# A change to a kernel

A Trainium2 kernel in raw Bass. Each change is traced through the code before it is run; then its result is given, and at the end why.

## The inputs

From the reference program:

~~~python
kernel_name = 'mk_decoder_postln_d2_seqx_r8_80f535'
~~~

The reference program's inputs, by name, type and shape:

~~~text
x: float32 [16, 256, 128]
ctx_768: float32 [16, 64, 96]
L0_attn_norm_w: float32 [128]
L0_attn_norm_b: float32 [128]
L0_attn_in_proj_w: float32 [128, 512]
L0_attn_conv_w: float32 [256, 1, 4]
L0_attn_conv_b: float32 [256]
L0_attn_x_proj_w: float32 [256, 288]
L0_attn_dt_proj_w: float32 [256, 256]
L0_attn_dt_proj_b: float32 [256]
L0_attn_A_log: float32 [256, 16]
L0_attn_D_param: float32 [256]
L0_attn_out_proj_w: float32 [256, 128]
L0_xattn_w_q: float32 [128, 1024]
L0_xattn_w_kv: float32 [96, 2048]
L0_xattn_w_out: float32 [1024, 128]
L0_xattn_b_out: float32 [128]
L0_ffn_switch_w: float32 [128, 8]
L0_ffn_switch_b: float32 [8]
L0_ffn_w1: float32 [8, 128, 512]
L0_ffn_b1: float32 [8, 512]
L0_ffn_w2: float32 [8, 512, 128]
L0_ffn_b2: float32 [8, 128]
L1_attn_WQ_w: float32 [128, 128]
L1_attn_WQ_b: float32 [128]
L1_attn_WK_w: float32 [128, 128]
L1_attn_WK_b: float32 [128]
L1_attn_WV_w: float32 [128, 128]
L1_attn_WV_b: float32 [128]
L1_attn_Wo_w: float32 [128, 128]
L1_attn_Wo_b: float32 [128]
L1_xattn_ln1_g: float32 [128]
L1_xattn_ln1_b: float32 [128]
L1_xattn_ln2_g: float32 [96]
L1_xattn_ln2_b: float32 [96]
L1_xattn_Wq: float32 [128, 128]
L1_xattn_bq: float32 [128]
L1_xattn_Wk: float32 [96, 128]
L1_xattn_bk: float32 [128]
L1_xattn_Wv: float32 [96, 128]
L1_xattn_bv: float32 [128]
L1_xattn_Wo: float32 [128, 128]
L1_xattn_bo: float32 [128]
L1_ffn_w_gate: float32 [512, 128]
L1_ffn_w_up: float32 [512, 128]
L1_ffn_w_down: float32 [128, 512]
~~~

## The kernel

This version passes the check below. Parts that the changes do not touch are left out, as marked.

~~~python
import numpy as np
import concourse.bass as bass
from concourse import mybir
from concourse.alu_op_type import AluOpType as ALU
from contextlib import ExitStack
F32 = mybir.dt.float32
BF16 = mybir.dt.bfloat16
ACT = mybir.ActivationFunctionType
AX = mybir.AxisListType
P = 128
B, T, D = 16, 256, 128
NTILE = B * T // P
# ... lines 13 to 31 left out
class Steps:
    def __init__(self, stage, name, names, ahead=0):
        self.sem, self.names, self.next, self.ahead = stage.sem(name), list(names), 0, ahead
        self.apart = stage.apart()
    def step(self, name):
        assert self.names[self.next] == name, (self.names[self.next], name)
        self.next = (self.next + 1) % len(self.names)
        return 1
    def at(self, name, u):
        return (u + self.ahead) * len(self.names) + self.names.index(name) + 1
    def begin(self, eng):
        eng.sem_inc(self.sem, self.ahead * len(self.names))
def wait(eng, steps, name, u):
    if isinstance(u, int) and u < 0:
        return
    eng.wait_ge(steps.sem, steps.at(name, u))
# ... lines 48 to 77 left out
def layer_norm_stats(dve, u, src, stats, mv, own):
    n = src.shape[1]
    for t in range(n):
        i = dve.bn_stats(stats[:, t, :], src[:, t, :])
    i.then_inc(own.sem, own.step("stats"))
    wait_apart(dve, own, "stats", u)
    for t in range(n):
        i = dve.bn_aggr(mv[:, t, :], stats[:, t, :])
    i.then_inc(own.sem, own.step("aggr"))
    wait(dve, own, "aggr", u)
    dve.tensor_scalar_add(mv[:, :, 1], mv[:, :, 1], EPS).then_inc(own.sem, own.step("var"))
def layer_norm_out(dve, u, src, mv, rstd, out, own, pool_s, name, stored=None):
    wait(dve, pool_s, "rstd", u)
    if stored is not None and not (isinstance(u, int) and u < 1):
        dve.wait_ge(stored, 16 * u)
    for t in range(src.shape[1]):
        i = dve.tensor_scalar(out[:, t, :], src[:, t, :], mv[:, t, 0:1], rstd[:, t:t + 1], ALU.subtract, ALU.mult)
    i.then_inc(own.sem, own.step(name))
def power_of_var(pool, u, rstd, mv, half_neg, dve_s, own):
    wait(pool, dve_s, "var", u)
    pool.tensor_tensor(rstd[:], mv[:, :, 1], half_neg[:].broadcast_to(list(rstd.shape)),
                       ALU.pow).then_inc(own.sem, own.step("rstd"))
# ... lines 100 to 103 left out
def mamba_stage(nc, x_in, x_out, w):
    DI, DS, DC = 256, 16, 4
    H = DI // P
    UB = 2
    N = UB * T
    NT = N // P
    U = B // UB
    x_in = x_in.rearrange("(u b) (j p) d -> u p (b j) d", b=UB, p=P)
    x_out = x_out.rearrange("(u b) (j p) d -> u p (b j) d", b=UB, p=P)
    with Stage(nc, "mb") as s:
# ... lines 114 to 126 left out
        half_neg = s.sb("half_neg", [P, 1])
        xt = [s.sb(f"xt{k}", [P, NT, D]) for k in range(2)]
        xn = s.sb("xn", [P, NT, D])
# ... lines 130 to 132 left out
        mv = s.sb("mv", [P, NT, 2])
        rstd = s.sb("rstd", [P, NT])
# ... lines 135 to 137 left out
        xb = [s.sb(f"xb{k}", [P, H, N]) for k in range(2)]
# ... lines 139 to 157 left out
        xo = s.sb("xo", [P, NT, D])
# ... lines 159 to 163 left out
        x_ld = [s.sem(f"x_ld{k}") for k in range(2)]
# ... lines 165 to 180 left out
        act_b = Steps(s, "act_b", ["dA0", "dA1"] + sum(
            [([f"dA{n + 2}"] if n + 2 < DS else []) + [f"cs{n}"] for n in ns], []), 1)
        dve_b = Steps(s, "dve_b", ["dBx0"] + sum(
            [([f"dBx{n + 1}"] if n + 1 < DS else []) + [f"h{n}"] for n in ns], []), 1)
# ... lines 185 to 208 left out
                sp.sem_inc(sp_s.sem, sp_s.step("stored"))
# ... lines 210 to 220 left out
        def _(pe):
# ... lines 222 to 230 left out
            def step(u, k, front, states, tail):
# ... lines 232 to 261 left out
                def turn():
                    wait(pe, dve_f, "xn", u)
                    wait(pe, act_f, "rel1", u - 1)
                    for t in range(NT):
                        m = pe.transpose(wk[0][:, t * P:(t + 1) * P], xn[:, t, :], ident[:])
                    m.then_inc(pe_f.sem, pe_f.step("xT"))
# ... lines 268 to 297 left out
        def _(sc):
            A = nc.scalar.activation
# ... lines 300 to 362 left out
        def _(dve):
# ... lines 364 to 371 left out
            def step(u, k, front, states, tail):
# ... lines 373 to 403 left out
                def residual():
                    wait(dve, pe_t, "out", uc)
                    dve.wait_ge(xr_ld, 16 * uc + 16)
                    wait(dve, dve_t, "xo", uc - 1)
                    V.scalar_tensor_tensor(r[:].rearrange("p t d -> p (t d)"), xr[:].rearrange("p t d -> p (t d)"),
                                           2.0, wk[1][:], ALU.mult, ALU.add).then_inc(dve_t.sem, dve_t.step("r"))
# ... lines 410 to 474 left out
            def step(u, k, front, states, tail):
                ub, uc = u - 1, u - 2
                def state(n):
                    wait(pool, dve_b, f"h{n}", ub)
                    wait(pool, act_b, f"cs{n}", ub)
                    ring_wait(pool, pe_b, "y", n - R, ub)
                    row = cs[n % R][:].unsqueeze(1).broadcast_to([P, H, N])
                    nc.gpsimd.tensor_tensor(g[n % R][:], h[n % R][:], row,
                                            ALU.mult).then_inc(pool_b.sem, pool_b.step(f"g{n}"))
                between(pool, u, k, states, state, [
                    (0, front, lambda: power_of_var(pool, u, rstd, mv, half_neg, dve_f, pool_f)),
                    (4, tail, lambda: power_of_var(pool, uc, orstd, omv, half_neg, dve_t, pool_t))])
# ... lines 487 to 489 left out
def load_count(u, k):
    return 16 * (u // 2) + 16 if isinstance(u, int) else 8 * u + 16 - 8 * k
def xattn0_stage(nc, x_in, x_out, w):
    NH, DH, DC, S = 16, 64, 96, 64
    PAIRS = NH // 2
    SCALE = DH ** -0.5
    NT = T // P
    U = B
    x_in = x_in.rearrange("u (j p) d -> u p j d", p=P)
    x_out = x_out.rearrange("u (j p) d -> u p j d", p=P)
    with Stage(nc, "xa") as s:
# ... lines 501 to 510 left out
        half_neg = s.sb("half_neg", [P, 1])
        xt = [s.sb(f"xt{k}", [P, NT, D]) for k in range(2)]
        cu = [s.sb(f"cu{k}", [DC, S]) for k in range(2)]
        xb = [s.sb(f"xb{k}", [P, NT, D]) for k in range(2)]
        xT = s.sb("xT", [P, T])
# ... lines 516 to 523 left out
        mv = s.sb("mv", [P, NT, 2])
        rstd = s.sb("rstd", [P, NT])
        xo = s.sb("xo", [P, NT, D])
# ... lines 527 to 531 left out
        x_ld = [s.sem(f"x_ld{k}") for k in range(2)]
# ... lines 533 to 538 left out
        sp_c = Steps(s, "sp_c", ["stored"], 1)
        pe_a = Steps(s, "pe_a", ["V", "xT"], 1)
        act_a = Steps(s, "act_a", ["V", "xT"], 1)
        pool_a = Steps(s, "pool_a", ["xb"], 1)
        pe_b = Steps(s, "pe_b", ["S0", "S1"], 1)
        act_b = Steps(s, "act_b", ["exp0", "exp1"], 1)
        dve_b = Steps(s, "dve_b", ["max0", "sub0", "max1", "sub1", "sum0", "rec0", "sum1", "rec1"], 1)
        pool_b = Steps(s, "pool_b", ["norm0", "norm1"], 1)
        pe_c = Steps(s, "pe_c", ["T0", "T1", "out"], 1)
        act_c = Steps(s, "act_c", ["T0", "T1"], 1)
        dve_c = Steps(s, "dve_c", ["r", "stats", "aggr", "var", "xo"], 1)
        pool_c = Steps(s, "pool_c", ["rstd"], 1)
# ... lines 551 to 569 left out
                sp.sem_inc(sp_c.sem, sp_c.step("stored"))
            loads_ahead(sp, U, load, store)
        @block.tensor
        def _(pe):
# ... lines 574 to 600 left out
            def step(u, k, in_a, in_b, in_c):
# ... lines 602 to 612 left out
                def scores(q):
                    if q == 0:
                        wait(pe, act_a, "xT", ub)
                    wait(pe, dve_b, f"sub{q}", ub - 1)
                    for c in range(2):
                        m = pe.matmul(sps[q][:, 8 * c:8 * c + 8, :], xT[:, q * P:(q + 1) * P],
                                      kall[:, ub, 8 * c:8 * c + 8, :], start=True, stop=True)
                    m.then_inc(pe_b.sem, pe_b.step(f"S{q}"))
# ... lines 621 to 647 left out
                    m.then_inc(pe_a.sem, pe_a.step("xT"))
# ... lines 649 to 678 left out
                    nc.scalar.activation(xT[:], xps[:, 0:T], ACT.Copy).then_inc(act_a.sem, act_a.step("xT"))
# ... lines 680 to 728 left out
            def step(u, k, in_a, in_b, in_c):
                ub, kb, uc = u - 1, 1 - k, u - 2
                if in_b:
                    for q in range(NT):
                        wait(pool, dve_b, f"rec{q}", ub)
                        nc.gpsimd.tensor_tensor(e[kb][q][:], e[kb][q][:],
                                                rc[:, q, :].unsqueeze(2).broadcast_to([P, NH, S]),
                                                ALU.mult).then_inc(pool_b.sem, pool_b.step(f"norm{q}"))
                if in_c:
                    power_of_var(pool, uc, rstd, mv, half_neg, dve_c, pool_c)
                if in_a:
                    pool.wait_ge(x_ld[k], load_count(u, k))
                    wait(pool, pe_a, "xT", u)
                    wait(pool, dve_c, "r", u - 2)
                    nc.gpsimd.tensor_tensor(xb[k][:], xt[k][:], bias[:].unsqueeze(1).broadcast_to([P, NT, D]),
                                            ALU.add).then_inc(pool_a.sem, pool_a.step("xb"))
            three_deep(pool, U, step)
def switch_stage(nc, x_in, x_out, w):
    E, F = 8, 512
    FC = F // P
    NT = 4
    U = NTILE // NT
# ... lines 751 to 758 left out
    with Stage(nc, "ff") as s:
# ... lines 760 to 763 left out
        earlier = s.sb("earlier", [P, 2, P], BF16)
# ... lines 765 to 771 left out
        half_neg = s.sb("half_neg", [P, 1])
        zeros = s.sb("zeros", [P, D])
        x = s.sb("x", [P, NTILE, D])
        xt = [s.sb(f"xt{k}", [P, NT, D]) for k in range(2)]
        xT = [s.sb(f"xT{k}", [P, NT * P]) for k in range(2)]
# ... lines 777 to 807 left out
        mv = s.sb("mv", [P, NT, 2])
        rstd = s.sb("rstd", [P, NT])
        xo = s.sb("xo", [P, NT, D])
# ... lines 811 to 817 left out
        x_ld = [s.sem(f"x_ld{k}") for k in range(2)]
# ... lines 819 to 866 left out
            def step(u, k, a, b, c):
                if a:
                    wait(sp, pe_x, "xT", u - 2)
                    sp.dma_start(xs[k][:], sorted_in[u]).then_inc(xs_ld[k], 16)
# ... lines 871 to 877 left out
        def _(pe):
# ... lines 879 to 881 left out
            def turn(u, k):
                pe.wait_ge(x_ld[k], load_count(u, k))
                wait(pe, act_r, "xT", u - 2)
                for t in range(NT):
                    m = pe.transpose(xps[k][:, t * P:(t + 1) * P], xt[k][:, t, :], ident[:])
                m.then_inc(pe_r.sem, pe_r.step("xT"))
# ... lines 888 to 918 left out
                    m.then_inc(pe_x.sem, pe_x.step("xT"))
# ... lines 920 to 938 left out
        def _(sc):
            A = nc.scalar.activation
            for steps in (act_x, act_h, act_y):
                steps.begin(sc)
            def turn(u, k):
                wait(sc, pe_r, "xT", u)
                wait(sc, pe_l, "lg", u - 2)
                A(xT[k][:], xps[k][:], ACT.Copy).then_inc(act_r.sem, act_r.step("xT"))
            two_deep(sc, U, turn, lambda u, k: None)
            wait(sc, dve_p, "sub", 0)
            A(df[:], df[:], ACT.Exp).then_inc(act_p.sem, act_p.step("exp"))
            def step(u, k, in_a, in_b, in_c):
                ub, kb, uc = u - 1, 1 - k, u - 2
                if in_b:
                    for t in range(2):
                        wait(sc, dve_h, f"b{t}", ub)
                        wait(sc, pe_y, f"t{t}", ub - 2)
                        A(g[kb][t][:], hb[t][:], ACT.Gelu_apprx_tanh).then_inc(act_h.sem, act_h.step(f"g{t}"))
                if in_a:
                    wait(sc, pe_x, "xT", u)
                    wait(sc, pe_h, "h1", u - 2)
                    A(xsT[k][:], xps[0][:, 0:2 * P], ACT.Copy).then_inc(act_x.sem, act_x.step("xT"))
                if in_c:
                    wait(sc, pe_y, "t0", uc)
                    wait(sc, pe_y, "y", uc - 1)
                    A(hT[0][:], tps[0][:], ACT.Copy).then_inc(act_y.sem, act_y.step("t0"))
            three_deep(sc, SU, step)
        @block.vector
        def _(dve):
# ... lines 968 to 974 left out
            def keep(u, k):
                dve.wait_ge(x_ld[k], load_count(u, k))
                V.tensor_copy(x[:, bass.ds(u * NT, NT), :], xt[k][:]).then_inc(dve_r.sem, dve_r.step("x"))
            def logits(u, k):
                wait(dve, pe_l, "lg", u)
                V.tensor_tensor(lg[:, bass.ds(u * NT, NT), :], lps[:, 0:NT * E].rearrange("p (t e) -> p t e", e=E),
                                swb[:].unsqueeze(1).broadcast_to([P, NT, E]),
                                ALU.add).then_inc(dve_l.sem, dve_l.step("lg"))
# ... lines 983 to 1010 left out
            done("before", V.tensor_tensor(upto[:], upto[:], tot[:], ALU.subtract))
# ... lines 1012 to 1029 left out
            def step(u, k, in_a, in_b, in_c):
                ub, kb, uc = u - 1, 1 - k, u - 2
                if in_b:
                    ex = [dve.value_load(expert[0:1, bass.ds(2 * ub + t, 1)], min_val=0, max_val=E - 1)
                          for t in range(2)]
                    for t in range(2):
                        wait(dve, pe_h, f"h{t}", ub)
                        wait(dve, act_h, f"g{t}", ub - 1)
                        V.tensor_tensor(hb[t][:], hps[t][:], of_tile(b1, ex[t]),
                                        ALU.add).then_inc(dve_h.sem, dve_h.step(f"b{t}"))
# ... lines 1040 to 1053 left out
            def out(u, k):
                dve.wait_ge(y_ld[k], NT * load_count(u, k))
                wait(dve, dve_o, "xo", u - 1)
# ... lines 1057 to 1066 left out
        def _(pool):
            G = nc.gpsimd
# ... lines 1069 to 1073 left out
            def store(u, k):
                if not isinstance(u, int):
                    pool.wait_ge(ys_st[k], load_count(u - 2, k))
                pool.sem_inc(pool_y.sem, pool_y.step("free"))
                wait(pool, dve_y, "y", u)
                G.dma_start(sorted_out[u], ys[k][:]).then_inc(ys_st[k], 16)
# ... lines 1080 to 1096 left out
def attn_stage(nc, x_in, x_out, w):
    NH, DK, NT, U = 16, 8, T // P, B
    PAIRS, QUADS = NH // 2, NH // 4
    SL = 64
# ... lines 1101 to 1104 left out
    with Stage(nc, "sa") as s:
# ... lines 1106 to 1112 left out
        bo = s.sb("bo", [P, D])
        rcos = s.sb("rcos", [P, NT, 2, DK])
        rsin = s.sb("rsin", [P, NT, 2, DK])
        half_neg = s.sb("half_neg", [P, 1])
        xt = [s.sb(f"xt{k}", [P, NT, D]) for k in range(2)]
        xb = [s.sb(f"xb{k}", [P, NT, D]) for k in range(2)]
        xT = s.sb("xT", [P, T])
        qkv = s.sb("qkv", [P, NT, 3 * D])
        ra = s.sb("ra", [P, 2, NT, NH, DK])
        rb = s.sb("rb", [P, 2, NT, NH, DK])
        dif = s.sb("dif", [P, 2, NT, NH, DK])
        qs = [s.sb(f"qs{k}", [P, NT, NH, SL], BF16) for k in range(2)]
        ks = s.sb("ks", [P, NT, NH, SL], BF16)
        qT = [s.sb(f"qT{k}", [P, PAIRS, T], BF16) for k in range(2)]
        kT = [s.sb(f"kT{k}", [P, PAIRS, 2, T], BF16) for k in range(2)]
        qmT = s.sb("qmT", [P, PAIRS, T], BF16)
# ... lines 1129 to 1133 left out
        an = s.sb("an", [P, NT, NH, DK])
        aT = s.sb("aT", [P, T])
        r = s.sb("r", [P, NT, D])
        stats = s.sb("stats", [P, NT, 6])
        mv = s.sb("mv", [P, NT, 2])
        rstd = s.sb("rstd", [P, NT])
        xo = s.sb("xo", [P, NT, D])
        sps = [s.ps(f"sps{k}", [P, 2, 512]) for k in range(2)]
        mps = s.ps("mps", [P, 2, 512])
        ops = s.ps("ops", [P, QUADS, T])
        mpsb = mps[:].rearrange("p a b -> p (a b)").bitcast(BF16).rearrange("p (a t) -> p a t", t=T)
        w_ld = s.sem("w_ld")
        x_ld = [s.sem(f"x_ld{k}") for k in range(2)]
        st = s.sem("st")
        setup = s.sem("setup")
        pe_a = Steps(s, "pe_a", ["xT", "qkv0", "qkv1", "kT", "qT"], 1)
# ... lines 1150 to 1156 stand in the diff
        act_b = Steps(s, "act_b", ["qmT"] + [f"exp{a}" for a in prs] + ["ots"], 1)
        dve_b = Steps(s, "dve_b", [f"max{a}" for a in prs] + ["m1", "e1", "m2", "e2", "m3", "qmT"], 1)
        sp_c = Steps(s, "sp_c", ["stored"], 1)
        pe_c = Steps(s, "pe_c", ["ot", "aT", "out"], 1)
        act_c = Steps(s, "act_c", ["aT"], 1)
        dve_c = Steps(s, "dve_c", ["rc", "an", "r", "stats", "aggr", "var", "xo"], 1)
        pool_c = Steps(s, "pool_c", ["rstd"], 1)
        block = s.block()
        loads = [(ident, w["ident"]), (identb, w["identb"]), (mask_q, w["mask_q"]), (mask_k, w["mask_k"]),
                 (wqkv, w["wqkv"]), (bqkv, w["bqkv"]), (woT, w["woT"]), (bo, w["bo"]), (rcos, w["rcos"]),
                 (rsin, w["rsin"])]
        LOADED = 16 * len(loads)
        @block.sync
        def _(sp):
            for dst, src in loads:
                sp.dma_start(dst[:], src).then_inc(w_ld, 16)
            sp_c.begin(sp)
            def load(u, k):
                wait(sp, pool_a, "xb", u - 2)
                sp.dma_start(xt[k][:], x_in[u]).then_inc(x_ld[k], 16)
            def store(u):
                wait(sp, dve_c, "xo", u)
                sp.dma_start(x_out[u], xo[:]).then_inc(st, 16)
                sp.wait_ge(st, 16 * u + 16)
                sp.sem_inc(sp_c.sem, sp_c.step("stored"))
            loads_ahead(sp, U, load, store)
        @block.tensor
        def _(pe):
# ... lines 1185 to 1188 left out
            def turn(src):
                for a in range(PAIRS):
                    for t in range(NT):
                        pair = src[:, t, 2 * a:2 * a + 2, :].rearrange("p h s -> p (h s)")
                        m = pe.transpose(mpsb[:, a, t * P:(t + 1) * P], pair, identb[:])
                return m
            def step(u, k, in_a, in_b, in_c):
                ub, kb, uc = u - 1, 1 - k, u - 2
                def maxima(a):
                    if a == 0:
                        wait(pe, dve_a, "qT", ub)
                    wait(pe, act_b, f"exp{PAIRS - 2 + a}", ub - 1) if a < 2 else wait(pe, dve_b, f"max{a - 2}", ub)
                    for hh in range(2):
                        bank = sps[a % 2][:, hh, :]
                        pe.matmul(bank[:, 0:P], qT[kb][:, a, 0:P], kT[kb][:, a, hh, 0:P], start=True, stop=False)
                        pe.matmul(bank[:, 0:P], identb[:], mask_q[:], start=False, stop=True)
                        pe.matmul(bank[:, P:3 * P], qT[kb][:, a, P:T], kT[kb][:, a, hh, :], start=True, stop=False)
                        m = pe.matmul(bank[:, 2 * P:3 * P], identb[:], mask_q[:], start=False, stop=True)
                    m.then_inc(pe_b.sem, pe_b.step(f"M{a}"))
                def scores(a):
                    if a == 0:
                        wait(pe, act_b, "qmT", ub)
                        wait(pe, dve_b, "qmT", ub)
                    wait(pe, dve_b, f"max{PAIRS - 2 + a}", ub) if a < 2 else wait(pe, act_b, f"exp{a - 2}", ub)
                    for hh in range(2):
                        bank = sps[a % 2][:, hh, :]
                        pe.matmul(bank[:, 0:T], kT[kb][:, a, hh, 0:P], qmT[:, a, :], start=True, stop=False)
                        pe.matmul(bank[:, 0:P], identb[:], mask_k[:], start=False, stop=True)
                        pe.matmul(bank[:, T:3 * P], kT[kb][:, a, hh, P:T], qmT[:, a, P:T], start=True, stop=False)
                        m = pe.matmul(bank[:, T:3 * P], identb[:], mask_k[:], start=False, stop=True)
                    m.then_inc(pe_b.sem, pe_b.step(f"S{a}"))
                def values(a):
                    if a == 0:
                        wait(pe, act_b, "ots", ub - 1)
                    wait(pe, act_b, f"exp{a}", ub)
                    for hh in range(2):
                        h = 2 * a + hh
                        out = ops[VS * (h % 4):VS * (h % 4) + VS, h // 4, :]
                        pe.matmul(out, vs[kb][:, 0, h, :], p[a % 2][:, hh, 0:T], start=True, stop=False)
# ... lines 1228 to 1234 stand in the diff
                            m = pe.transpose(mps[:, t, q * P:(q + 1) * P], ots[:, q, t * P:(t + 1) * P], ident[:])
                    m.then_inc(pe_c.sem, pe_c.step("ot"))
                def piece_aT():
                    wait(pe, dve_c, "an", uc)
                    for t in range(NT):
                        m = pe.transpose(mps[:, 0, t * P:(t + 1) * P], an[:, t, :, :].rearrange("p h d -> p (h d)"),
                                         ident[:])
# ... lines 1242 to 1249 stand in the diff
                    m.then_inc(pe_a.sem, pe_a.step("xT"))
                def piece_out():
                    wait(pe, act_c, "aT", uc)
                    for t in range(NT):
                        m = pe.matmul(mps[:, 0, T + t * P:T + (t + 1) * P], aT[:, t * P:(t + 1) * P], woT[:],
                                      start=True, stop=True)
# ... lines 1256 to 1310 stand in the diff
            A = nc.scalar.activation
            for steps in (act_a, act_b, act_c):
                steps.begin(sc)
            def step(u, k, in_a, in_b, in_c):
                ub, kb, uc = u - 1, 1 - k, u - 2
                def weights(a):
# ... lines 1317 to 1326 stand in the diff
                    A(xT[:], mps[:, 1, 0:T], ACT.Copy).then_inc(act_a.sem, act_a.step("xT"))
                if in_b:
# ... lines 1329 to 1336 stand in the diff
                    weights(6), weights(7)
                    wait(sc, pe_b, f"o{PAIRS - 1}", ub)
                    wait(sc, pe_c, "ot", ub - 1)
                    A(ots[:], ops[:], ACT.Copy).then_inc(act_b.sem, act_b.step("ots"))
            three_deep(sc, U, step)
        @block.vector
        def _(dve):
            V = nc.vector
            for steps in (dve_a, dve_b, dve_c):
                steps.begin(dve)
            V.memset(half_neg[:], -0.5)
            V.memset(ks[:], 0.0)
            for k in range(2):
                V.memset(qs[k][:], 0.0)
                V.memset(kT[k][:], 0.0)
# ... lines 1352 to 1354 left out
            V.memset(ks[:, :, :, NPR:NPR + 3], 1.0)
# ... lines 1356 to 1360 left out
            def step(u, k, in_a, in_b, in_c):
# ... lines 1362 to 1364 left out
                def maxima(a):
                    wait(dve, pe_b, f"M{a}", ub)
                    heads = slice(2 * a, 2 * a + 2)
                    V.tensor_reduce(mx[:, 0, heads], sps[a % 2][:, :, 0:P], axis=AX.X, op=ALU.max)
                    done(dve_b, f"max{a}", V.tensor_reduce(mx[:, 1, heads], sps[a % 2][:, :, P:3 * P], axis=AX.X,
                                                           op=ALU.max))
# ... lines 1371 to 1376 left out
                def bias(t):
                    wait(dve, pe_a, f"qkv{t}", u)
                    wait(dve, pool_a, "rope", u - 1)
                    done(dve_a, f"qkv{t}", V.tensor_tensor(qkv[:, t, :], mps[:, 1 - t, 0:3 * D], bqkv[:], ALU.add))
                def parts():
                    wait(dve, pool_a, "rope", u)
                    wait(dve, pe_b, "qmT", u - 2)
                    wait(dve, pe_a, "kT", u - 1)
# ... lines 1385 to 1393 left out
                    done(dve_a, "q2", V.tensor_copy(slot(qs[k], 3, 1, 2), part(dif, 0, 2)))
                    wait(dve, dve_a, "kd1", u)
                    done(dve_a, "k2", V.tensor_copy(slot(ks, 1, 3, 2), part(dif, 1, 2)))
                    wait(dve, dve_a, "q2", u)
                    done(dve_a, "qd2", V.tensor_tensor(part(dif, 0), part(dif, 0), slot(qs[k], 3), ALU.subtract))
                    wait(dve, dve_a, "k2", u)
                    done(dve_a, "kd2", V.tensor_tensor(part(dif, 1), part(dif, 1), slot(ks, 1), ALU.subtract))
                    wait(dve, dve_a, "qd2", u)
                    done(dve_a, "q3", V.tensor_copy(slot(qs[k], 5), part(dif, 0)))
                    wait(dve, dve_a, "kd2", u)
                    done(dve_a, "k3", V.tensor_copy(slot(ks, 2), part(dif, 1)))
                def normalise():
                    wait(dve, pe_c, "ot", uc)
                    heads = mps[:].rearrange("p t (h s) -> p t h s", s=VS)
                    done(dve_c, "rc", V.reciprocal(rc[:], heads[:, :, :, DK]))
                    wait(dve, dve_c, "rc", uc)
                    wait(dve, pe_c, "aT", uc - 1)
                    for t in range(NT):
                        i = V.tensor_tensor(an[:, t], heads[:, t, :, 0:DK],
                                            rc[:, t, :].unsqueeze(2).broadcast_to([P, NH, DK]), ALU.mult)
                    done(dve_c, "an", i)
                def residual():
                    wait(dve, pe_c, "out", uc)
                    wait(dve, dve_c, "xo", uc - 1)
                    done(dve_c, "r", V.tensor_tensor(r[:], xb[k][:],
# ... lines 1419 to 1437 stand in the diff
                        wait(dve, dve_b, f"m{n + 1}", ub)
                        done(dve_b, f"e{n + 1}", V.tensor_tensor(mx[:], mx[:], qs[kb][:, :, :, NPR + n], ALU.add))
# ... lines 1440 to 1454 stand in the diff
                    done(dve_a, "kT", V.tensor_copy(kT[k][SL:P, :, 1, :], mpsb[SL:P]))
# ... lines 1456 to 1461 stand in the diff
            G = nc.gpsimd
            for steps in (pool_a, pool_c):
                steps.begin(pool)
            pool.wait_ge(setup, 2)
            pool.wait_ge(w_ld, LOADED)
# ... lines 1467 to 1480 stand in the diff
                        i = G.tensor_copy(vs[k][:, t, :, 0:DK], qkv[:, t, 2 * D:].rearrange("p (h d) -> p h d", d=DK))
                    i.then_inc(pool_a.sem, pool_a.step("v"))
                    wait(pool, dve_a, "kd1", u - 1)
                    def of(t):
                        return qkv[:, t, 0:2 * D].rearrange("p (a h d) -> p a h d", a=2, d=DK)
                    for t in range(NT):
                        i = G.tensor_tensor(ra[:, :, t], of(t), rcos[:, t].unsqueeze(2).broadcast_to([P, 2, NH, DK]),
                                            ALU.mult)
                    i.then_inc(pool_a.sem, pool_a.step("ra"))
                    for t in range(NT):
                        for a in range(2):
                            dst, src = slice(a * HK, (a + 1) * HK), slice((1 - a) * HK, (2 - a) * HK)
                            i = G.tensor_tensor(rb[:, :, t, :, dst], of(t)[:, :, :, src],
                                                rsin[:, t, :, dst].unsqueeze(2).broadcast_to([P, 2, NH, HK]),
                                                ALU.mult)
# ... lines 1496 to 1501 stand in the diff
    SCALE = D ** -0.5
    NT = UB * T // P
    N = UB * T
    U = B // UB
    CT = B * S // P
    x_in = x_in.rearrange("(u b) (j p) d -> u p (b j) d", b=UB, p=P)
    x_out = x_out.rearrange("(u b) (j p) d -> u p (b j) d", b=UB, p=P)
    with Stage(nc, "xb") as s:
        ident = s.sb("ident", [P, P])
        g1b1 = s.sb("g1b1", [P, 2])
# ... lines 1512 to 1517 left out
        bo = s.sb("bo", [P, D])
# ... lines 1519 to 1524 left out
        kT = s.sb("kT", [P, B * S])
        vT = s.sb("vT", [P, B * S])
        vo = s.sb("vo", [S, B, D])
        half_neg = s.sb("half_neg", [P, 1])
        xt = [s.sb(f"xt{k}", [P, NT, D]) for k in range(2)]
        xb = [s.sb(f"xb{k}", [P, NT, D]) for k in range(2)]
        xn = s.sb("xn", [P, NT, D])
        xT = s.sb("xT", [P, N])
        qT = s.sb("qT", [P, N])
        istats = s.sb("istats", [P, NT, 6])
        imv = s.sb("imv", [P, NT, 2])
        irstd = s.sb("irstd", [P, NT])
# ... lines 1537 to 1543 left out
        mv = s.sb("mv", [P, NT, 2])
        rstd = s.sb("rstd", [P, NT])
        xo = s.sb("xo", [P, NT, D])
# ... lines 1547 to 1552 left out
        x_ld = [s.sem(f"x_ld{k}") for k in range(2)]
# ... lines 1554 to 1559 left out
        sp_c = Steps(s, "sp_c", ["stored"], 1)
        pe_a = Steps(s, "pe_a", ["xT", "q"], 1)
        act_a = Steps(s, "act_a", ["xT", "q"], 1)
        dve_a = Steps(s, "dve_a", ["stats", "aggr", "var", "xn"], 1)
        pool_a = Steps(s, "pool_a", ["rstd", "xb"], 1)
        pe_b = Steps(s, "pe_b", ["S"], 1)
        act_b = Steps(s, "act_b", ["exp"], 1)
        dve_b = Steps(s, "dve_b", ["max", "sub", "sum", "rec", "norm"], 1)
        pe_c = Steps(s, "pe_c", ["pT", "out"], 1)
        act_c = Steps(s, "act_c", ["pT"], 1)
        dve_c = Steps(s, "dve_c", ["r", "stats", "aggr", "var", "xo"], 1)
        pool_c = Steps(s, "pool_c", ["rstd"], 1)
# ... lines 1572 to 1576 left out
        def _(sp):
# ... lines 1578 to 1580 left out
            def load(u, k):
                wait(sp, pool_a, "xb", u - 2)
                wait(sp, dve_a, "xn", u - 2)
                sp.dma_start(xt[k][:], x_in[u]).then_inc(x_ld[k], 16)
            def store(u):
                wait(sp, dve_c, "xo", u)
                sp.dma_start(x_out[u], xo[:]).then_inc(st, 16)
                sp.wait_ge(st, 16 * u + 16)
                sp.sem_inc(sp_c.sem, sp_c.step("stored"))
            loads_ahead(sp, U, load, store)
        @block.tensor
        def _(pe):
# ... lines 1593 to 1613 left out
            def step(u, k, in_a, in_b, in_c):
# ... lines 1615 to 1621 left out
                    m.then_inc(pe_b.sem, pe_b.step("S"))
                if in_c:
                    wait(pe, act_c, "pT", uc - 1)
# ... lines 1625 to 1627 left out
                    m.then_inc(pe_c.sem, pe_c.step("pT"))
                    wait(pe, act_c, "pT", uc)
# ... lines 1630 to 1633 left out
                    m.then_inc(pe_c.sem, pe_c.step("out"))
                if in_a:
                    wait(pe, dve_a, "xn", u)
# ... lines 1637 to 1639 left out
                    m.then_inc(pe_a.sem, pe_a.step("xT"))
                    wait(pe, act_a, "xT", u)
                    wait(pe, act_a, "q", u - 1)
                    pe.matmul(qps[:], wq[:], xT[:], start=True, stop=True).then_inc(pe_a.sem, pe_a.step("q"))
            three_deep(pe, U, step)
        @block.scalar
        def _(sc):
            A = nc.scalar.activation
# ... lines 1648 to 1660 left out
            for g in range(B // 4):
                wait(sc, once_pe, f"vo{g}", 0)
                A(vo[:, 4 * g:4 * g + 4, :], banks[g % 2][0:S, :].rearrange("p (b d) -> p b d", b=4),
                  ACT.Copy).then_inc(once_act.sem, once_act.step(f"vo{g}"))
            def step(u, k, in_a, in_b, in_c):
                ub, kb, uc = u - 1, 1 - k, u - 2
                if in_c:
                    wait(sc, pe_c, "pT", uc)
                    wait(sc, pe_c, "out", uc - 1)
                    A(pT[:], tps[0:S, :], ACT.Copy).then_inc(act_c.sem, act_c.step("pT"))
                if in_b:
                    wait(sc, dve_b, "sub", ub)
                    A(e[kb][:], e[kb][:], ACT.Exp, scale=SCALE).then_inc(act_b.sem, act_b.step("exp"))
                if in_a:
                    wait(sc, pe_a, "xT", u)
                    wait(sc, pe_a, "q", u - 1)
                    A(xT[:], xps[:], ACT.Identity, bias=g1b1[:, 1:2],
                      scale=g1b1[:, 0:1]).then_inc(act_a.sem, act_a.step("xT"))
                    wait(sc, pe_a, "q", u)
                    wait(sc, pe_b, "S", u - 1)
                    A(qT[:], qps[:], ACT.Identity, bias=bqkv[:, 0:1]).then_inc(act_a.sem, act_a.step("q"))
            three_deep(sc, U, step)
        @block.vector
        def _(dve):
            V = nc.vector
            for steps in (dve_a, dve_b, dve_c):
                steps.begin(dve)
            V.memset(half_neg[:], -0.5).then_inc(setup, 1)
            dve.wait_ge(w_ld, LOADED)
            layer_norm_in(dve, 0, cx, cstats, cmv, crstd, cn, once_dve, once_pool, "cn", lambda: None)
            def step(u, k, in_a, in_b, in_c):
# ... lines 1692 to 1697 stand in the diff
                    done("max", V.tensor_reduce(mx[:], sc, axis=AX.X, op=ALU.max))
                    wait(dve, dve_b, "max", ub)
# ... lines 1700 to 1716 stand in the diff
                if in_c:
                    wait(dve, pe_c, "out", uc)
                    wait(dve, pool_a, "xb", uc)
                    wait(dve, dve_c, "xo", uc - 1)
                    V.tensor_tensor(r[:], xb[k][:], ops[:].rearrange("p (t d) -> p t d", t=NT),
                                    ALU.add).then_inc(dve_c.sem, dve_c.step("r"))
                    wait(dve, dve_c, "r", uc)
                    layer_norm_stats(dve, uc, r, stats, mv, dve_c)
                    wait(dve, sp_c, "stored", uc - 1)
                    layer_norm_out(dve, uc, r, mv, rstd, xo, dve_c, pool_c, "xo")
            three_deep(dve, U, step)
        @block.gpsimd
        def _(pool):
            for steps in (pool_a, pool_c):
# ... lines 1731 to 1733 left out
            G = nc.gpsimd
            def power(dst, src, dve_s, own, u, n):
                wait(pool, dve_s, "var", u)
                G.tensor_tensor(dst[:], src[:, :, 1], half_neg[:].broadcast_to([P, n]),
                                ALU.pow).then_inc(own.sem, own.step("rstd"))
            power(crstd, cmv, once_dve, once_pool, 0, CT)
            def step(u, k, in_a, in_b, in_c):
                if in_a:
                    power(irstd, imv, dve_a, pool_a, u, NT)
                if in_c:
                    power(rstd, mv, dve_c, pool_c, u - 2, NT)
                if in_a:
                    pool.wait_ge(x_ld[k], load_count(u, k))
                    wait(pool, dve_c, "r", u - 2)
                    G.tensor_tensor(xb[k][:], xt[k][:], bo[:].unsqueeze(1).broadcast_to([P, NT, D]),
                                    ALU.add).then_inc(pool_a.sem, pool_a.step("xb"))
            three_deep(pool, U, step)
def quant_stage(nc, x_in, x_out, w):
    F = 512
    FC = F // P
    NT = 4
    N = NT * P
    U = B * T // N
# ... lines 1757 to 1759 left out
    with Stage(nc, "qf") as s:
# ... lines 1761 to 1768 left out
        half_neg = s.sb("half_neg", [P, 1])
        xt = [s.sb(f"xt{k}", [P, NT, D]) for k in range(2)]
# ... lines 1771 to 1788 left out
        mv = s.sb("mv", [P, NT, 2])
        rstd = s.sb("rstd", [P, NT])
        xo = s.sb("xo", [P, NT, D])
# ... lines 1792 to 1797 left out
        x_ld = [s.sem(f"x_ld{k}") for k in range(2)]
# ... lines 1799 to 1803 left out
        sp_c = Steps(s, "sp_c", ["stored"], 1)
        pe_a = Steps(s, "pe_a", ["xT"], 1)
        act_a = Steps(s, "act_a", ["xT"], 1)
        dve_a = Steps(s, "dve_a", ["am", "clip", "rec", "sc", "gs", "us", "xr", "xq"], 1)
        pe_b = Steps(s, "pe_b", [f"gu{t}" for t in ts], 1)
        act_b = Steps(s, "act_b", [f"g{t}" for t in ts], 1)
        dve_b = Steps(s, "dve_b", sum([[f"h{t}", f"am{t}"] for t in ts], []) + ["clip", "rec", "sc", "hs"]
                      + [f"hr{t}" for t in ts] + [f"hq{t}" for t in ts], 1)
        pe_c = Steps(s, "pe_c", [f"hT{t}" for t in ts] + ["down"], 1)
        act_c = Steps(s, "act_c", [f"hT{t}" for t in ts], 1)
        dve_c = Steps(s, "dve_c", ["r", "stats", "aggr", "var", "xo"], 1)
        pool_c = Steps(s, "pool_c", ["rstd"], 1)
# ... lines 1816 to 1819 left out
        def _(sp):
# ... lines 1821 to 1823 left out
            def load(u, k):
                wait(sp, dve_a, "xr", u - 2)
                sp.dma_start(xt[k][:], x_in[u]).then_inc(x_ld[k], 16)
            def store(u):
                wait(sp, dve_c, "r", u - 1)
                sp.dma_start(xc[:], x_in[u]).then_inc(xc_ld, 16)
                wait(sp, dve_c, "xo", u)
                sp.dma_start(x_out[u], xo[:]).then_inc(st, 16)
                sp.wait_ge(st, 16 * u + 16)
                sp.sem_inc(sp_c.sem, sp_c.step("stored"))
            loads_ahead(sp, U, load, store)
        @block.tensor
        def _(pe):
# ... lines 1837 to 1841 left out
            def step(u, k, in_a, in_b, in_c):
                ub, kb, uc = u - 1, 1 - k, u - 2
                def gate_up(t):
# ... lines 1845 to 1847 left out
                    wait(pe, act_b, f"g{(t - 2) % NT}", before)
# ... lines 1849 to 1853 left out
                def turn_hidden(t):
                    wait(pe, dve_b, f"hq{t}", uc)
                    wait(pe, act_c, f"hT{(t - 2) % NT}", uc if t >= 2 else uc - 1)
                    for c in range(FC):
                        m = pe.transpose(tps[t % 2][:, c * P:(c + 1) * P], hq[k][:, t, c * P:(c + 1) * P], identb[:])
                    m.then_inc(pe_c.sem, pe_c.step(f"hT{t}"))
# ... lines 1860 to 1863 left out
                if in_a:
# ... lines 1865 to 1868 left out
                    m.then_inc(pe_a.sem, pe_a.step("xT"))
# ... lines 1870 to 1873 left out
                if in_c:
                    wait(pe, dve_c, "r", uc - 1)
                    for t in ts:
                        wait(pe, act_c, f"hT{t}", uc)
# ... lines 1878 to 1880 left out
                    m.then_inc(pe_c.sem, pe_c.step("down"))
            three_deep(pe, U, step)
        @block.scalar
        def _(sc):
            A = nc.scalar.activation
            for steps in (act_a, act_b, act_c):
                steps.begin(sc)
            def step(u, k, in_a, in_b, in_c):
                ub, kb, uc = u - 1, 1 - k, u - 2
                def gate(t):
# ... lines 1891 to 1894 left out
                    A(gt[t % 2][:], gps[t % 2][:], ACT.Silu,
                      scale=gs[kb][:, t:t + 1]).then_inc(act_b.sem, act_b.step(f"g{t}"))
                def hidden(t):
                    wait(sc, pe_c, f"hT{t}", uc)
                    wait(sc, pe_c, "down", uc - 1)
                    A(hqT[:, t, :], tps[t % 2][:, 0:F], ACT.Copy).then_inc(act_c.sem, act_c.step(f"hT{t}"))
# ... lines 1901 to 1904 left out
                if in_a:
                    wait(sc, pe_a, "xT", u)
                    wait(sc, pe_b, f"gu{NT - 1}", u - 2)
                    A(xqT[k][:], xps[:], ACT.Copy).then_inc(act_a.sem, act_a.step("xT"))
# ... lines 1909 to 1914 left out
        def _(dve):
# ... lines 1916 to 1922 left out
            V.memset(half_neg[:], -0.5).then_inc(once.sem, once.step("set"))
# ... lines 1924 to 1948 left out
                    V.tensor_scalar(sc_x[:], sc_x[:], 127.0, None, ALU.mult).then_inc(dve_a.sem, dve_a.step("sc"))
# ... lines 1950 to 1973 left out
                    V.tensor_scalar(hsc[:], hsc[:], 127.0, None, ALU.mult).then_inc(dve_b.sem, dve_b.step("sc"))
# ... lines 1975 to 2002 left out
            def step(u, k, in_a, in_b, in_c):
                ub, kb, uc = u - 1, 1 - k, u - 2
                if in_c:
                    power_of_var(pool, uc, rstd, mv, half_neg, dve_c, pool_c)
# ... lines 2007 to 2061 left out
def attn_layout(i):
# ... lines 2063 to 2072 left out
    return {
# ... lines 2074 to 2077 left out
        "woT": p["Wo_w"].T, "bo": np.tile(p["Wo_b"], (P, 1)),
# ... lines 2079 to 2102 left out
def kernel(**inputs):
# ... lines 2104 to 2114 left out
    weights = {name: {**shared, **{k: dram(f"{name}_w_{k}", a) for k, a in layout(inputs).items()}}
# ... lines 2116 to 2120 left out
~~~

## The check

Each version is built for the chip and then run in the instruction-level simulator with its race detector on. The run must end, and the outputs must be finite and agree with the reference within bounds. A version can fail by a data race, a semaphore race, a deadlock, NaN or inf, wrong values, a read of memory that it has not written, or a refusal by the build. The simulator fills memory that was never written with NaN and refuses most reads of bytes that still belong to an earlier tile. The race detector takes semaphore waits and drains, with what follows from them, as order. Queue order serves between TensorE's matmuls and transposes, except in the row-tile case below; on another engine it does not order a compute instruction's write after an earlier compute instruction's read, whatever the distance. It also counts as data races, when nothing orders them, two engines on one PSUM bank and 32-partition quadrant, reads included; two matmuls from different row tiles of one tiling mode into one bank and quadrant; and two Pool instructions in which different Q7 cores both read or both write the same 16 partitions, the cores being counted from each operand's start partition. A wait on an engine's compute instruction covers its earlier compute instructions. Most reads of SBUF or PSUM bytes last written under another tensor's name are refused, padding included.

## Change 1, to the kernel above

~~~diff
--- before.py
+++ after.py
@@ -1150,7 +1150,7 @@
         act_a = Steps(s, "act_a", ["xT"], 1)
         dve_a = Steps(s, "dve_a", ["qkv0", "qkv1", "q1", "k1", "k1b", "qd1", "kd1", "q2", "k2", "qd2", "kd2", "q3", "k3",
                                    "kT", "qT"], 1)
-        pool_a = Steps(s, "pool_a", ["xb", "v", "ra", "rb", "rope"], 1)
+        pool_a = Steps(s, "pool_a", ["v", "ra", "rb", "rope", "xb"], 1)
         prs = range(PAIRS)
         pe_b = Steps(s, "pe_b", [f"M{a}" for a in prs] + ["qmT"] + sum(
             [([f"S{a}"] if a < PAIRS else []) + ([f"o{a - 1}"] if a else []) for a in range(PAIRS + 1)], []), 1)
@@ -1228,7 +1228,11 @@
                         m = pe.matmul(out[:, P:T], vs[kb][:, 1, h, :], p[a % 2][:, hh, T:3 * P], start=False, stop=True)
                     m.then_inc(pe_b.sem, pe_b.step(f"o{a}"))
                 def piece_ot():
-                    wait(pe, dve_a, "qT", min(u - 1, U - 1) if isinstance(u, int) else u - 1)
+                    if in_b:
+                        wait(pe, act_b, "qmT", ub)
+                        wait(pe, dve_b, "qmT", ub)
+                    else:
+                        wait(pe, dve_c, "r", uc - 1)
                     wait(pe, act_b, "ots", uc)
                     for t in range(NT):
                         for q in range(QUADS):
@@ -1242,8 +1246,6 @@
                     m.then_inc(pe_c.sem, pe_c.step("aT"))
                 def piece_xT():
                     pe.wait_ge(x_ld[k], load_count(u, k))
-                    if in_c:
-                        wait(pe, dve_c, "an", uc)
                     wait(pe, dve_a, "qT", u - 1)
                     for t in range(NT):
                         m = pe.transpose(mps[:, 1, t * P:(t + 1) * P], xt[k][:, t, :], ident[:])
@@ -1256,55 +1258,43 @@
                     m.then_inc(pe_c.sem, pe_c.step("out"))
                 def piece_qkv():
                     wait(pe, act_a, "xT", u)
-                    if in_c:
-                        wait(pe, dve_c, "r", uc)
                     for t in range(NT):
                         pe.matmul(mps[:, 1 - t, 0:3 * D], xT[:, t * P:(t + 1) * P], wqkv[:], start=True,
                                   stop=True).then_inc(pe_a.sem, pe_a.step(f"qkv{t}"))
-                if in_c:
-                    piece_ot()
                 if in_b:
                     maxima(0), maxima(1)
-                if in_c:
-                    piece_aT()
                 if in_a:
                     piece_xT()
                 if in_b:
                     maxima(2), maxima(3)
-                if in_c:
-                    piece_out()
-                if in_b:
-                    maxima(4), maxima(5)
                 if in_a:
                     piece_qkv()
                 if in_b:
-                    maxima(6), maxima(7)
+                    for a in range(4, PAIRS):
+                        maxima(a)
                     wait(pe, dve_b, "m3", ub)
                     if in_a:
                         wait(pe, dve_a, "qkv1", u)
                     turn(qs[kb]).then_inc(pe_b.sem, pe_b.step("qmT"))
-                    for a in range(4):
-                        scores(a)
+                for a in range(PAIRS + 1):
+                    if in_b:
+                        if a < PAIRS:
+                            scores(a)
                         if a:
                             values(a - 1)
-                if in_a:
-                    wait(pe, dve_a, "k3", u)
-                    if in_b:
-                        wait(pe, act_b, "qmT", ub)
-                        wait(pe, dve_b, "qmT", ub)
-                    turn(ks).then_inc(pe_a.sem, pe_a.step("kT"))
-                if in_b:
-                    for a in range(4, 6):
-                        scores(a)
-                        values(a - 1)
-                if in_a:
-                    wait(pe, dve_a, "kT", u)
-                    turn(qs[k]).then_inc(pe_a.sem, pe_a.step("qT"))
-                if in_b:
-                    for a in range(6, PAIRS + 1):
-                        if a < PAIRS:
-                            scores(a)
-                        values(a - 1)
+                    if in_c and a < 3:
+                        (piece_ot, piece_aT, piece_out)[a]()
+                    if in_a and a == 4:
+                        wait(pe, dve_a, "k3", u)
+                        if in_b:
+                            wait(pe, act_b, "qmT", ub)
+                            wait(pe, dve_b, "qmT", ub)
+                        if in_c:
+                            wait(pe, dve_c, "r", uc)
+                        turn(ks).then_inc(pe_a.sem, pe_a.step("kT"))
+                    if in_a and a == 6:
+                        wait(pe, dve_a, "kT", u)
+                        turn(qs[k]).then_inc(pe_a.sem, pe_a.step("qT"))
             three_deep(pe, U, step)
         @block.scalar
         def _(sc):
@@ -1317,10 +1307,6 @@
                     wait(sc, pe_b, f"S{a}", ub)
                     wait(sc, pe_b, f"o{(a - 2) % PAIRS}", ub if a >= 2 else ub - 1)
                     A(p[a % 2][:], sps[a % 2][:, :, 0:3 * P], ACT.Exp).then_inc(act_b.sem, act_b.step(f"exp{a}"))
-                if in_c:
-                    wait(sc, pe_c, "aT", uc)
-                    wait(sc, pe_c, "out", uc - 1)
-                    A(aT[:], mps[:, 0, 0:T], ACT.Copy).then_inc(act_c.sem, act_c.step("aT"))
                 if in_a:
                     wait(sc, pe_a, "xT", u)
                     wait(sc, pe_a, "qkv1", u - 1)
@@ -1329,8 +1315,13 @@
                     wait(sc, pe_b, "qmT", ub)
                     wait(sc, pe_b, f"S{PAIRS - 1}", ub - 1)
                     A(qmT[:, 0:PAIRS // 2, :], mpsb[:, 0:PAIRS // 2, :], ACT.Copy).then_inc(act_b.sem, act_b.step("qmT"))
-                    for a in range(4):
-                        weights(a)
+                    weights(0), weights(1)
+                if in_c:
+                    wait(sc, pe_c, "aT", uc)
+                    wait(sc, pe_c, "out", uc - 1)
+                    A(aT[:], mps[:, 0, 0:T], ACT.Copy).then_inc(act_c.sem, act_c.step("aT"))
+                if in_b:
+                    weights(2), weights(3)
                 if in_b:
                     weights(4), weights(5)
                 if in_b:
@@ -1419,19 +1410,14 @@
                                                      mps[:, 0, T:].rearrange("p (t d) -> p t d", t=NT), ALU.add))
                     wait(dve, dve_c, "r", uc)
                     layer_norm_stats(dve, uc, r, stats, mv, dve_c)
-                if in_c:
-                    normalise()
                 if in_b:
                     for a in range(4):
                         maxima(a)
-                if in_c:
-                    residual()
-                if in_b:
-                    maxima(4), maxima(5)
                 if in_a:
                     bias(0), bias(1)
                 if in_b:
-                    maxima(6), maxima(7)
+                    for a in range(4, PAIRS):
+                        maxima(a)
                     wait(dve, dve_b, f"max{PAIRS - 1}", ub)
                     done(dve_b, "m1", V.tensor_scalar(qs[kb][:, :, :, NPR], mx[:], -1.0, None, ALU.mult))
                     for n in range(2):
@@ -1440,15 +1426,17 @@
                         wait(dve, dve_b, f"e{n + 1}", ub)
                         done(dve_b, f"m{n + 2}", V.tensor_scalar(qs[kb][:, :, :, NPR + n + 1], mx[:], -1.0, None,
                                                                  ALU.mult))
-                if in_c:
-                    wait(dve, sp_c, "stored", uc - 1)
-                    layer_norm_out(dve, uc, r, mv, rstd, xo, dve_c, pool_c, "xo")
                 if in_b:
                     wait(dve, pe_b, "qmT", ub)
                     wait(dve, pe_b, f"S{PAIRS - 1}", ub - 1)
                     done(dve_b, "qmT", V.tensor_copy(qmT[:, PAIRS // 2:, :], mpsb[:, PAIRS // 2:, :]))
+                if in_c:
+                    normalise()
                 if in_a:
                     parts()
+                if in_c:
+                    residual()
+                if in_a:
                     wait(dve, pe_a, "kT", u)
                     wait(dve, pe_b, f"S{PAIRS - 1}", u - 2)
                     V.tensor_copy(kT[k][0:SL, :, 0, :], mpsb[0:SL])
@@ -1456,6 +1444,9 @@
                     wait(dve, pe_a, "qT", u)
                     wait(dve, pe_b, f"M{PAIRS - 1}", u - 2)
                     done(dve_a, "qT", V.tensor_copy(qT[k][:], mpsb))
+                if in_c:
+                    wait(dve, sp_c, "stored", uc - 1)
+                    layer_norm_out(dve, uc, r, mv, rstd, xo, dve_c, pool_c, "xo")
             three_deep(dve, U, step)
         @block.gpsimd
         def _(pool):
@@ -1467,14 +1458,7 @@
             HK = DK // 2
             def step(u, k, in_a, in_b, in_c):
                 uc = u - 2
-                if in_c:
-                    power_of_var(pool, uc, rstd, mv, half_neg, dve_c, pool_c)
                 if in_a:
-                    pool.wait_ge(x_ld[k], load_count(u, k))
-                    wait(pool, pe_a, "xT", u)
-                    wait(pool, dve_c, "r", uc)
-                    G.tensor_tensor(xb[k][:], xt[k][:], bo[:].unsqueeze(1).broadcast_to([P, NT, D]),
-                                    ALU.add).then_inc(pool_a.sem, pool_a.step("xb"))
                     wait(pool, dve_a, "qkv1", u)
                     wait_apart(pool, pe_b, f"o{PAIRS - 1}", u - 2)
                     for t in range(NT):
@@ -1496,6 +1480,13 @@
                     i.then_inc(pool_a.sem, pool_a.step("rb"))
                     wait(pool, pool_a, "rb", u)
                     G.tensor_tensor(ra[:], ra[:], rb[:], ALU.add).then_inc(pool_a.sem, pool_a.step("rope"))
+                    pool.wait_ge(x_ld[k], load_count(u, k))
+                    wait(pool, pe_a, "xT", u)
+                    wait(pool, dve_c, "r", uc)
+                    G.tensor_tensor(xb[k][:], xt[k][:], bo[:].unsqueeze(1).broadcast_to([P, NT, D]),
+                                    ALU.add).then_inc(pool_a.sem, pool_a.step("xb"))
+                if in_c:
+                    power_of_var(pool, uc, rstd, mv, half_neg, dve_c, pool_c)
             three_deep(pool, U, step)
 def xattn1_stage(nc, x_in, x_out, w):
     DC, S, UB = 96, 64, 2
@@ -1692,6 +1683,12 @@
                 ub, kb, uc = u - 1, 1 - k, u - 2
                 def done(name, i):
                     i.then_inc(dve_b.sem, dve_b.step(name))
+                if in_a:
+                    dve.wait_ge(x_ld[k], load_count(u, k))
+                    layer_norm_stats(dve, u, xt[k], istats, imv, dve_a)
+                if in_a:
+                    wait(dve, pe_a, "xT", u - 1)
+                    layer_norm_out(dve, u, xt[k], imv, irstd, xn, dve_a, pool_a, "xn")
                 if in_b:
                     wait(dve, pe_b, "S", ub)
                     sc = sps[:, 0:NT * S].rearrange("p (t s) -> p t s", s=S)
@@ -1700,17 +1697,12 @@
                     wait(dve, pe_c, "pT", ub - 2)
                     done("sub", V.tensor_tensor(e[kb][:], sc, mx[:].unsqueeze(2).broadcast_to([P, NT, S]),
                                                 ALU.subtract))
-                if in_a:
-                    dve.wait_ge(x_ld[k], load_count(u, k))
-                    layer_norm_stats(dve, u, xt[k], istats, imv, dve_a)
-                if in_a:
-                    wait(dve, pe_a, "xT", u - 1)
-                    layer_norm_out(dve, u, xt[k], imv, irstd, xn, dve_a, pool_a, "xn")
                 if in_b:
                     wait(dve, act_b, "exp", ub)
                     done("sum", V.tensor_reduce(sm[:], e[kb][:], axis=AX.X, op=ALU.add))
                     wait(dve, dve_b, "sum", ub)
                     done("rec", V.reciprocal(rc[:], sm[:]))
+                if in_b:
                     wait(dve, dve_b, "rec", ub)
                     done("norm", V.tensor_tensor(e[kb][:], e[kb][:], rc[:].unsqueeze(2).broadcast_to([P, NT, S]),
                                                  ALU.mult))
~~~

### Trace

1. Hunks in order, stage `sa` unless named.
 - `pool_a` names become v, ra, rb, rope, xb.
 - `piece_ot` gets new waits; `piece_xT` loses the wait on `an`; `piece_qkv` loses the wait on `r`.
 - PE order becomes M0-1, xT, M2-3, qkv, M4-7, qmT, then a loop a=0..8 with S{a}, o{a-1}, ot/aT/out at a=0/1/2, kT at 4 and qT at 6. The buffer is `mps` (two banks).
 - ACT moves the `aT` copy behind `weights(1)`.
 - DVE moves `normalise` behind the qmT copy, `residual` behind `parts`, and `layer_norm_out` to the end.
 - Pool moves the xb add behind rope, then `power_of_var`.
 - Stage `xb`: DVE runs LN stats and LN out of u before max/sub of ub.

2. Step counters. `step()` asserts name order.
 - `pe_b`: M0..M7, qmT, then S0, S1, o0, S2, o1, ..., S7, o6, o7. The loop emits S{a} then o{a-1}, and at a=8 only o7.
 - `pe_a`: xT, qkv0, qkv1, kT (a=4), qT (a=6). `pe_c`: ot, aT, out.
 - `act_b`: qmT, exp0..7, ots. `act_c` has only aT.
 - `dve_c`: rc, an (normalise), r, stats, aggr, var, xo. `dve_a`: qkv0, qkv1, parts, kT, qT.
 - Pool emits v, ra, rb, rope, xb, matching the new list.
 All asserts hold, also for u=0 (only a) and u=U+1 (only c), U=16.

3. `mps` through a middle step u. Bank 1 is written by xT after `wait(pe, dve_a, "qT", u - 1)`. Can an earlier reader still be live once the `an` wait is gone? In step u-1, ot/aT/out came before kT, and kT waited for r(uc-1) and k3; qT waited for DVE kT. The last reader is the DVE qT copy, which is waited for.
 qkv0 writes bank 1 after ACT xT(u). qkv1 writes bank 0, free since qT(u-1). Dropping the `r` wait is sound because r(uc) now comes later in the same step.

4. qmT turn: PE waits m3 and `qkv1` of u, so bias has read both banks. ACT reads mpsb[:,0:4] (4 x 512 B = bank 0) and DVE mpsb[:,4:8] (bank 1): no shared bank. ot waits for both copies, and for ots(uc), which ACT wrote in step u-1. DVE then reads both banks for rc and an; `piece_aT` waits "an". ACT copies bank 0; `piece_out` waits `act_c "aT"` before writing columns 256..511 of bank 0. DVE reads those for r; kT waits `dve_c "r"`. Every engine handover on each bank has a wait.

5. Ends. u=1: no c; kT waits k3 and both qmT copies. u=16: no a; the qmT turn overwrites qT(15), and `maxima(0)` waited `dve_a "qT"` of 15. u=17: ot takes the else branch and waits r(15-1=14), issued in step 16 after all other `mps` uses; ACT's qmT and aT reads were waited for by PE in step 16. Sound.

6. Is there a cycle in a middle step? DVE qmT copy <- PE qmT <- m3. ot <- qmT copies. normalise <- ot. aT on PE follows S1 and o0; o0 needs exp0, which ACT issues before its aT copy. exp1 needs S1 and an old o7. S2 needs exp0; o1 needs exp1; out needs ACT aT. ACT weights(2) needs S2 and o0, both issued by then.
 parts <- rope(u) <- qkv1(u), o7(u-2), kd1(u-1): none needs r(uc). kT at a=4 <- k3 and r(uc); residual <- out (a=2). Then xb(u) <- r(uc), rstd(uc) <- var(uc), and LN out <- rstd(uc). No cycle.

7. SP: load(u) waits xb(u-2), which now completes later. xb(u) still needs r(u-2), hence xo(u-3) and stored(u-4), as before; the added need, rope(u), rests on load u only. xo(u-2) formerly stood behind bias(u), so it already needed load(u). `loads_ahead` is left out, but the dependence on loads and stores has not widened.

8. `residual` reads `xb[k]` with no printed wait on xb. Formerly rope(u) covered xb. Is there still an order? For u<=15, `parts` waits rope(u), later on Pool than xb(u-2). For u=16, xb(14) precedes rope(15), waited for in step 15. For u=17, xb(15) comes after rope(15), so rope does not cover it. But Pool's `power_of_var` of 14, in step 16, stands behind xb(15), and DVE's LN out in step 16 waits `pool_s "rstd"` of 14. A wait on an engine's compute instruction covers its earlier compute instructions, so xb(15) is ordered. This is close, but closed.

9. Pool write-after-read: rb(u) overwrites what rope(u-1) read; `wait(pool, dve_a, "kd1", u - 1)` comes first, and DVE reached kd1 after waiting rope(u-1). xb[k] is rewritten after r(u-2). rstd(uc) waits var(uc), which is later on `dve_c` than xo(uc-1). The xt slot: xb waits PE xT, and load waits xb.

10. DVE write-after-read in `sa`, which queue order does not give. rc(uc) versus an(uc-1): stats/aggr waits of uc-1 lie between. an versus the PE read: waits aT(uc-1). mv, stats, r: `wait(dve, dve_c, "xo", uc - 1)` precedes them. dif(u): DVE waits PE kT(u-1), which waited k3(u-1). Lines 1385 to 1393 are left out but unchanged. ots: waits ot(ub-1), now at a=0, long before o7.

11. Stage `xb`. bn_aggr(u) writes `imv`, which LN out(u-1) read on the same DVE. Formerly the wait on S(u-1) came first and implied xn(u-1). What orders it now? For u>=2, step u-1 runs the in_b block after xn(u-1), and its `wait(dve, dve_b, "max", ub)` covers the earlier xn. For u=1, step 0 has no b or c; between xn(0) and bn_aggr(1) stands `wait_apart(dve, own, "stats", u)` on stats(1), later than xn(0). Its body is left out; Pool also uses it on a PE step, so it reads as a real wait. bn_stats(1) rewriting istats is covered by the aggr(0) wait. Pool's read of imv(u-1) is covered by the rstd(u-1) wait.

12. More on `xb`. xn(u) waits xT(u-1), from PE's previous step; irstd(u) is Pool's first job in step u. Pool's xb(u-1) needs r(u-3), done in DVE step u-1. S(u-1) needs ACT q(u-1), queued behind exp(u-2), which waited sub(u-2); so sps stays protected although sub now follows xn. No cycle: xn(u) needs nothing of step u from PE or ACT. rc(ub) versus norm(ub-1): the max wait covers norm.

13. Weighing. No new operand, shape or buffer appears, so a build refusal has no footing. Every moved access found an ordering wait. The riskiest access is the last residual's read of xb(15), closed by LN out's wait on rstd(14) in step 16; next is imv at u=1, resting on `wait_apart`. The forecast is a pass.

Verdict before the run: it passes the check (chance of passing: 83 in 100).

### Result

The version passed the check.

## Why change 1 passed

A near version failed with a data race:

~~~text
PsumBankConflict: PSUM bank conflict (core 0): PE WRITE(sa_mps) and the earlier DVE READ(sa_mps) both use PSUM bank 4, partitions 0-31, and nothing orders them: the earlier instruction is DVE instruction #1999 and engine PE is only synchronized with DVE instructions through #1998.
Prior Instruction I-8660 : DVE TensorTensor wait:S[sa_dve_c]>=105 out=[dt.float32@sa_r_set:[[256, 128], [1, 256]]] in=[dt.float32@sa_xb0_set:[[256, 128], [1, 256]], dt.float32@sa_mps_set+256:[[1024, 128], [1, 256]]] op=AluOpType.add  update:S[sa_dve_c]++1
[cut]
~~~

From that version to this one:

~~~diff
--- before.py
+++ after.py
@@ -1232,4 +1232,6 @@
                         wait(pe, act_b, "qmT", ub)
                         wait(pe, dve_b, "qmT", ub)
+                    else:
+                        wait(pe, dve_c, "r", uc - 1)
                     wait(pe, act_b, "ots", uc)
                     for t in range(NT):
~~~

The weakest place is `piece_ot` in the final trip, when neither `in_a` nor `in_b` holds. It writes `mps`, whose bank 0 (columns 256 on) the previous trip's `residual` reads. In a middle trip the kT branch waits `wait(pe, dve_c, "r", uc)`, but only under `in_a`; from u=16 that wait is gone. At u=16, PE waits only up to `dve_c "an"` (in `piece_aT`) and ACT's aT, both before r(14). At u=17, `act_b "ots"` says nothing of DVE's r. The line that holds is `wait(pe, dve_c, "r", uc - 1)` in the else branch: uc=15, so r(14).

The near version lacks it, and its message fits. The DVE TensorTensor with `sa_dve_c>=105` waits for xo(13), since (13+1)*7+7=105. It is therefore r(14), reading `sa_mps_set+256` with `sa_xb0`. PE is synchronized through #1998 only, and r(14) is #1999. The PE write is likely `piece_ot` of u=17; the message does not name that instruction.

The deciding rule is in the check and the message: unordered accesses by two engines to one bank and quadrant conflict, reads included. The Trainium skill's PSUM page says the same of hardware when the accesses coincide in time. This pass says nothing about the chip.

The trace in hindsight. The forecast was right. Step 5 decided it: "waits r(15-1=14)" is exactly the order that the near version lacks. Step 11's u=1 case rested on the unprinted body of `wait_apart`, and step 7 on the unprinted `loads_ahead`; the pass settles both for the simulator. Step 8's xb(15) order, through Pool's rstd(14), is closed by printed lines. Step 13 named the xb(15) read and `imv` as riskiest; the near run points instead to the `mps` reuse that step 5 had already closed.

To carry over. When a pipelined stage's PSUM hand-over wait moves under a condition such as `in_a`, run the draining trips by hand. For each bank, find the wait that covers its last reader there.
